# A change to a kernel

A Trainium2 kernel in raw Bass for eight cores. Each change is traced through the code before it is run; then its result is given, and at the end why.

## The inputs

From the reference program:

~~~python
kernel_name = 'mk_dlrm_tower_d1_rec_r8_55c258'
~~~

The reference program's inputs, by name, type and shape, before any split over the cores:

~~~text
r_dense_features: float32 [2048, 128]
ids: int32 [2048, 26]
tbl_0: float32 [12500, 128]
tbl_1: float32 [1250, 128]
tbl_2: float32 [1000, 128]
tbl_3: float32 [12500, 128]
tbl_4: float32 [1250, 128]
tbl_5: float32 [1250, 128]
tbl_6: float32 [1000, 128]
tbl_7: float32 [125000, 128]
tbl_8: float32 [1000, 128]
tbl_9: float32 [1000, 128]
tbl_10: float32 [12500, 128]
tbl_11: float32 [1000, 128]
tbl_12: float32 [1250, 128]
tbl_13: float32 [1000, 128]
tbl_14: float32 [12500, 128]
tbl_15: float32 [1000, 128]
tbl_16: float32 [1250, 128]
tbl_17: float32 [1000, 128]
tbl_18: float32 [12500, 128]
tbl_19: float32 [1000, 128]
tbl_20: float32 [1000, 128]
tbl_21: float32 [12500, 128]
tbl_22: float32 [12500, 128]
tbl_23: float32 [12500, 128]
tbl_24: float32 [1250, 128]
tbl_25: float32 [1250, 128]
W_top1: float32 [607, 512]
b_top1: float32 [512]
W_top2: float32 [512, 256]
b_top2: float32 [256]
W_top3: float32 [256, 1]
~~~

## The kernel

This version passes the check below. Lines that stand in the diff are not repeated here, as marked.

~~~python
import concourse.bass as bass
from concourse import mybir
from contextlib import ExitStack
F32 = mybir.dt.float32
F32R = mybir.dt.float32r
I32 = mybir.dt.int32
ALU = mybir.AluOpType
ACT = mybir.ActivationFunctionType
CORES = 8
BATCH = 2048
P = 128
ROWS = BATCH // CORES
TILES = ROWS // P
TABLES = 26
# ... lines 15 to 31 stand in the diff
COLS = 7
BLOCK = 64
BLOCKS = ROWS // BLOCK
BLOCKS_OF_TILE = P // BLOCK
PER_BLOCK = len(GATHERED) * BLOCK // P
QUAD = 4
QUADS = -(-PER_BLOCK // QUAD)
GATHER_FEATURES = P // BLOCK
GROUP = P // STRIP
SEQ = BLOCK // GROUP
# ... lines 42 to 50 stand in the diff
            return ctx.enter_context(nc.sbuf_tensor(name, shape, dt))
        def pb(name, shape):
# ... lines 53 to 61 stand in the diff
        raw = sb("raw", [P, RAW, SEL, P])
        table_lo = sb("table_lo", [P, HELD, PARTED, P], F32R)
        table_hi = sb("table_hi", [P, HELD, PARTED, P], F32R)
        sel_rows = sb("sel_rows", [SEL, ROWS + SEL], I32)
# ... lines 66 to 80 stand in the diff
        h2 = sb("h2", [P, K2, ROWS])
        y_sb = sb("y_sb", [1, ROWS])
        blank = sb("blank", [P, P], F32R)
        blank_out = sb("blank_out", [P, 1])
        ps = [pb(f"ps{i}", [P, 2, 4 * P]) for i in range(3)]
        ps_t = [pb(f"ps_t{i}", [P, QUAD, P]) for i in range(QUADS)]
        def pair_bank(k):
# ... lines 88 to 95 stand in the diff
            return slice(P * u, P * (u + 1))
# ... lines 97 to 104 stand in the diff
        padded = sem("padded")
        row_idx_ready = sem("row_idx_ready")
        first_row_ready = sem("first_row_ready")
        sel_rows_ready = sem("sel_rows_ready")
        ids_spread = sem("ids_spread")
        act_idx_ready = sem("act_idx_ready")
        dve_idx_ready = sem("dve_idx_ready")
        act_one_hot_ready = sem("act_one_hot_ready")
        dve_one_hot_ready = sem("dve_one_hot_ready")
# ... lines 114 to 119 stand in the diff
        dve_sel_out = sem("dve_sel_out")
        transposed = sem("transposed")
        act_quads_out = sem("act_quads_out")
        dve_quads_out = sem("dve_quads_out")
        dense_out = sem("dense_out")
        w1_ready = sem("w1_ready")
        gram_ready = sem("gram_ready")
        act_products = sem("act_products")
        dve_products = sem("dve_products")
        layer1 = sem("layer1")
        h1_ready = sem("h1_ready")
        layer2 = sem("layer2")
        act_h2_ready = sem("act_h2_ready")
        dve_h2_ready = sem("dve_h2_ready")
        layer3 = sem("layer3")
        y_ready = sem("y_ready")
        y_out = sem("y_out")
        def act_quads(k, q):
            return QUADS * k + q + 1 if k < BLOCKS_OF_TILE else QUADS * BLOCKS_OF_TILE + k - BLOCKS_OF_TILE + q
        def dve_quads(k):
            return k - BLOCKS_OF_TILE + 1
        def gathers_of(q):
            return range(QUAD * q, min(QUAD * (q + 1), PER_BLOCK))
        def quad_slots(k, q):
            first = 1 + SEL + GATHER_FEATURES * QUAD * q
            last = first + GATHER_FEATURES * len(gathers_of(q))
# ... lines 146 to 153 stand in the diff
            return pair_bank(k).rearrange("p (f n) -> p f n", n=ROWS)[:, :, samples.start:samples.stop]
        def strip(i):
            return slice(STRIP * i, STRIP * (i + 1))
        def own_products(k, i, j):
            first = SLOTS * (i % 2) + COLS * j
            places = ps[k % 2][strip(i), :, 0:SEQ // 2 * PAIR_COLS].rearrange("a b (q m) -> a b q m", m=PAIR_COLS)
            return places[:, :, :, first:first + COLS].rearrange("a b q c -> a c b q")
        def product_strip(k, i, j):
            first = BLOCK * k + SEQ * i
            return products[strip(j), :, first:first + SEQ].rearrange("a c (b q) -> a c b q", b=2)
        ACT_STRIPS, DVE_STRIPS = range(0, GROUP // 2), range(GROUP // 2, GROUP)
        block = ctx.enter_context(nc.Block())
# ... lines 166 to 183 stand in the diff
        @block.gpsimd
        def _(pool):
            def gather(k, g):
                at = PER_BLOCK * k + g
                pool.indirect_dma_start(
                    rows[:, k, g, :], None, joined_table,
                    bass.IndirectOffsetOnAxis(row_idx[:, at:at + 1], 0)).then_inc(gathered[k][g // QUAD], 16)
            def pad_et(k, g):
                samples = slice(BLOCK * k + BLOCK * g // PER_BLOCK, BLOCK * k + BLOCK * (g + 1) // PER_BLOCK)
                pool.memset(et[:, samples, FEATS:STRIP], 0.0).then_inc(padded, 1)
# ... lines 194 to 201 stand in the diff
        def _(pe):
            def spread_ids(k):
                for i in range(2):
# ... lines 205 to 214 stand in the diff
                        pe.wait_ge(act_one_hot_ready, s + 1)
                    if 2 * k >= PARTED:
                        pe.wait_ge(chunks_in[s], 16)
                        for f in (2 * k, 2 * k + 1):
# ... lines 219 to 233 stand in the diff
                    pe.wait_ge(act_quads_out, act_quads(k - 1, q))
                elif k > BLOCKS_OF_TILE and q == 0:
                    pe.wait_ge(dve_quads_out, dve_quads(k - 1))
                elif k > BLOCKS_OF_TILE:
                    pe.wait_ge(act_quads_out, act_quads(k - 1, q))
                for g in gathers_of(q):
                    last = nc.tensor.transpose(ps_t[q][:, g - QUAD * q, :], rows[:, k, g, :], ident)
                last.then_inc(transposed, 1)
            def gram(k):
                if k == 0:
                    pe.wait_ge(dense_out, 1)
# ... lines 245 to 251 stand in the diff
                if k >= BLOCKS_OF_TILE:
                    pe.wait_ge(dve_quads_out, dve_quads(k))
                if k >= 2:
                    pe.wait_ge(act_products, k - 1)
                    pe.wait_ge(dve_products, k - 1)
                for q in range(SEQ):
                    for p in range(2):
                        first = BLOCK * k + 2 * SEQ * p + 2 * q
                        both = et[:, first:first + 2, :]
                        place = slice(q % (SEQ // 2) * PAIR_COLS, (q % (SEQ // 2) + 1) * PAIR_COLS)
# ... lines 262 to 292 stand in the diff
                if u == 0:
                    pe.wait_ge(dve_quads_out, dve_quads(BLOCKS - 1))
                else:
                    pe.wait_ge(y_ready, u)
                for k, h2_ready in enumerate((act_h2_ready, dve_h2_ready)):
                    pe.wait_ge(h2_ready, u + 1)
                    last = nc.tensor.matmul(y_bank(u), w3_sb[:, k:k + 1], h2[:, k, tile(u)], start=(k == 0), stop=(k == K2 - 1))
                last.then_inc(layer3, 1)
            def keep_warm(count):
                zeros_moving = blank.rearrange("p (o b) -> p o b", o=1).broadcast_to([P, 4, P])
                for _ in range(count):
                    nc.tensor.matmul(ps_t[0][:, :, :], blank[:, :], zeros_moving, start=True, stop=True)
            pe.wait_ge(zeros, 1)
            keep_warm(5)
# ... lines 307 to 339 stand in the diff
        def _(act):
# ... lines 341 to 353 stand in the diff
                    act.wait_ge(consts_in, 16)
                    act.wait_ge(act_idx_ready, len(ACT_SHIFTS))
                else:
                    act.wait_ge(act_one_hot_ready, s)
                if s >= HOTS:
                    act.wait_ge(stepped, s - HOTS + 1)
                nc.scalar.activation(squares[:, :], pair_idx(k), ACT.Square, bias=minus_chunk[:, s:s + 1]).then_inc(squares_ready, 1)
                act.wait_ge(squares_ready, s + 1)
                nc.scalar.activation(one_hot[:, s % HOTS, 2 * k:2 * k + 2, :].rearrange("p f n -> p (f n)"), squares[:, :],
                                     ACT.Relu, bias=1.0, scale=-1.0).then_inc(act_one_hot_ready, 1)
            def keep_selected(k, samples):
                act.wait_ge(selected[k], 1)
                nc.scalar.copy(sel_slots(k, samples), sel_sums(k, samples)).then_inc(act_sel_out, 1)
            def keep_dense():
                act.wait_ge(dense_in, 16)
                nc.scalar.copy(et[:, :, 0].rearrange("a (m q i) -> a m i q", q=SEQ, i=2),
                               dense[:, :].rearrange("a (m i q) -> a m i q", i=2, q=SEQ)).then_inc(dense_out, 1)
            def keep_quad(k, q):
                act.wait_ge(transposed, QUADS * k + q + 1)
                nc.scalar.copy(quad_slots(k, q), quad_features(q)).then_inc(act_quads_out, 1)
            def keep_products(k):
                act.wait_ge(gram_ready, k + 1)
                for i in ACT_STRIPS:
                    for j in range(GROUP):
# ... lines 378 to 424 stand in the diff
                elif s == 0:
# ... lines 426 to 440 stand in the diff
            def keep_quad(k, q):
                dve.wait_ge(transposed, QUADS * k + q + 1)
                nc.vector.tensor_copy(quad_slots(k, q), quad_features(q)).then_inc(dve_quads_out, 1)
            def keep_products(k):
                dve.wait_ge(gram_ready, k + 1)
                for i in DVE_STRIPS:
                    for j in range(GROUP):
                        last = nc.vector.tensor_copy(product_strip(k, i, j), own_products(k, i, j))
# ... lines 449 to 484 stand in the diff
    import concourse.bacc as bacc
    from concourse.bass_utils import run_bass_kernel_spmd
    nc = bacc.Bacc("TRN2", target_bir_lowering=False, num_devices=1)
    w_top1 = np.asarray(inputs["W_top1"])
    a, b = np.triu_indices(FEATS, k=1)
    slot = np.argsort(SLOT_FEATURES)
    low, high = np.minimum(slot[a], slot[b]), np.maximum(slot[a], slot[b])
    w_pairs = np.zeros((P, COLS, H1), w_top1.dtype)
# ... lines 493 to 532 stand in the diff
~~~

## The check

Each version is built for the chip and then run in the instruction-level simulator with its race detector on. The run must end, and the outputs must be finite and agree with the reference within bounds. A version can fail by a data race, a semaphore race, a deadlock, NaN or inf, wrong values, a read of memory that it has not written, or a refusal by the build. The simulator fills memory that was never written with NaN and refuses most reads of bytes that still belong to an earlier tile.

## Change 1, to the kernel above

~~~diff
--- before.py
+++ after.py
@@ -15,17 +15,22 @@
 FEATS = TABLES + 1
 SIZES = [12500, 1250, 1000, 12500, 1250, 1250, 1000, 125000, 1000, 1000, 12500, 1000, 1250,
          1000, 12500, 1000, 1250, 1000, 12500, 1000, 1000, 12500, 12500, 12500, 1250, 1250]
-SELECTED = [t for t in range(TABLES) if SIZES[t] <= 8 * P]
+EIGHTS = [t for t in range(TABLES) if SIZES[t] <= 8 * P]
+TENS = [t for t in range(TABLES) if 8 * P < SIZES[t] <= 10 * P][:2]
+SELECTED = TENS + EIGHTS
 GATHERED = [t for t in range(TABLES) if t not in SELECTED]
 SEL = len(SELECTED)
 PAIRS = SEL // 2
 CHUNKS = [-(-SIZES[t] // P) for t in SELECTED]
-STEPS = [(c, sum(c < n for n in CHUNKS)) for c in list(range(min(CHUNKS), max(CHUNKS))) + list(range(min(CHUNKS)))]
+STEPS = min(CHUNKS)
+EXTRA = max(CHUNKS) - STEPS
+LARGE = len(TENS)
 WHOLE = 2
 PARTED = SEL - WHOLE
-RAW, HELD, HOTS = 4, 3, 3
-PIECE = 640
+RAW, HELD, HOTS = 4, 2, 3
 DVE_PAIRS = PAIRS - 1
+SECOND_LOT = 2
+LOTS = 2
 SLOT_FEATURES = [0] + [1 + t for t in SELECTED + GATHERED]
 SLOTS = 28
 STRIP = 32
@@ -42,9 +47,8 @@
 PAIR_COLS = 2 * SLOTS
 H1, H2 = 512, 256
 K1, K2 = H1 // P, H2 // P
-W1_STEPS = COLS + 2
-W_PIECE = 512
-def dlrm(nc, x, ids, sel_ids, joined_table, chunks, consts, weights, y):
+W_PIECE = 1536
+def dlrm(nc, x, ids, sel_ids, joined_table, chunks, extra, consts, dense_weights, weights, y):
     ctx = ExitStack()
     with ctx:
         def sb(name, shape, dt=F32):
@@ -53,9 +57,9 @@
             return ctx.enter_context(nc.psum_tensor(name, shape, F32))
         def sem(name):
             return ctx.enter_context(nc.semaphore(name))
-        idx = sb("idx", [P, 1 + 2 * BLOCKS * PER_BLOCK], I32)
-        base_idx = idx[:, 1:].rearrange("p (i g) -> p i g", i=2)
-        first_row = sb("first_row", [P, 1])
+        idx = sb("idx", [P, 2 + 2 * BLOCKS * PER_BLOCK], I32)
+        base_idx = idx[:, 2:].rearrange("p (i g) -> p i g", i=2)
+        first_rows = sb("first_rows", [P, 2])
         row_idx = sb("row_idx", [P, BLOCKS * PER_BLOCK], I32)
         rows = sb("rows", [P, BLOCKS, PER_BLOCK, P])
         et = sb("et", [P, ROWS, STRIP])
@@ -66,15 +70,20 @@
         sel_rows_r = sb("sel_rows_r", [SEL, ROWS + SEL], F32R)
         sel_idx = sb("sel_idx", [P, SEL, ROWS])
         one_hot = sb("one_hot", [P, HOTS, SEL, ROWS], F32R)
+        raw_extra = sb("raw_extra", [P, EXTRA, LARGE, P])
+        extra_lo = sb("extra_lo", [P, EXTRA, LARGE, P], F32R)
+        extra_hi = sb("extra_hi", [P, EXTRA, LARGE, P], F32R)
+        extra_hot = sb("extra_hot", [P, EXTRA, LARGE, ROWS], F32R)
         squares = sb("squares", [P, 2 * ROWS])
-        consts_sb = sb("consts_sb", [P, P + CHUNKS[0] + K1 + 2 * K2])
+        consts_sb = sb("consts_sb", [P, P + STEPS + K1 + 2 * K2])
         ident = consts_sb[:, 0:P]
-        minus_chunk = consts_sb[:, P:P + CHUNKS[0]]
-        b1_sb, b2_sb, w3_sb = (consts_sb[:, P + CHUNKS[0] + first:P + CHUNKS[0] + last]
+        minus_chunk = consts_sb[:, P:P + STEPS]
+        b1_sb, b2_sb, w3_sb = (consts_sb[:, P + STEPS + first:P + STEPS + last]
                                for first, last in ((0, K1), (K1, K1 + K2), (K1 + K2, K1 + 2 * K2)))
-        w_sb = sb("w_sb", [P, W1_STEPS * H1 + K1 * H2])
-        w1 = w_sb[:, 0:W1_STEPS * H1].rearrange("p (c n) -> p c n", n=H1)
-        w2_sb = w_sb[:, W1_STEPS * H1:W1_STEPS * H1 + K1 * H2].rearrange("p (k n) -> p k n", n=H2)
+        w_dense = sb("w_dense", [P, 2, H1])
+        w_rest = sb("w_rest", [P, COLS * H1 + K1 * H2])
+        w1 = w_rest[:, 0:COLS * H1].rearrange("p (c n) -> p c n", n=H1)
+        w2_sb = w_rest[:, COLS * H1:COLS * H1 + K1 * H2].rearrange("p (k n) -> p k n", n=H2)
         dense = sb("dense", [P, ROWS])
         products = sb("products", [P, COLS, ROWS])
         h1 = sb("h1", [P, K1, ROWS])
@@ -88,8 +97,15 @@
             return ps[k // 2][:, k % 2, :]
         def table_sums(f):
             return pair_bank(f // 2)[:, ROWS * (f % 2):ROWS * (f % 2 + 1)]
-        def layer_bank(h):
-            return ps[2][:, h % 2, 0:P]
+        def first_layer(u, h):
+            return ps[2][:, u, P * h:P * h + P]
+        def second_layer(u, h):
+            return ps[u][:, h, 0:P]
+        def first_row(k):
+            kind = int(2 * k < LARGE)
+            return first_rows[:, kind:kind + 1]
+        def lots_done(s):
+            return LOTS + s
         def y_bank(u):
             return ps_t[0][0:1, u, :]
         def tile(u):
@@ -97,8 +113,10 @@
         idx_in = sem("idx_in")
         sel_rows_in = sem("sel_rows_in")
         consts_in = sem("consts_in")
-        chunks_in = [sem(f"chunks_in{s}") for s in range(len(STEPS))]
+        chunks_in = [sem(f"chunks_in{s}") for s in range(STEPS)]
+        extra_in = sem("extra_in")
         dense_in = sem("dense_in")
+        dense_weights_in = sem("dense_weights_in")
         weights_in = sem("weights_in")
         gathered = [[sem(f"gathered{k}_{q}") for q in range(QUADS)] for k in range(BLOCKS)]
         zeros = sem("zeros")
@@ -114,6 +132,9 @@
         squares_ready = sem("squares_ready")
         hi_ready = sem("hi_ready")
         lo_ready = sem("lo_ready")
+        extra_hi_ready = sem("extra_hi_ready")
+        extra_lo_ready = sem("extra_lo_ready")
+        extra_hot_ready = sem("extra_hot_ready")
         stepped = sem("stepped")
         selected = [sem(f"selected{k}") for k in range(PAIRS)]
         act_sel_out = sem("act_sel_out")
@@ -146,8 +167,10 @@
             return et[:, BLOCK * k:BLOCK * (k + 1), first:last].rearrange("p n f -> p f n")
         def quad_features(q):
             return ps_t[q][:, 0:len(gathers_of(q)), :].rearrange("p g (i n) -> p (g i) n", n=BLOCK)
-        ACT_PARTS = [(k, range(0, ROWS)) for k in (PAIRS - 1, 0, 1)]
-        DVE_PARTS = [(k, range(P * u, P * (u + 1))) for u in range(TILES) for k in range(2, PAIRS - 1)]
+        FIRST_TILE, SECOND_TILE, BOTH = range(0, P), range(P, ROWS), range(0, ROWS)
+        ACT_PARTS = [(5, BOTH), (2, BOTH), (1, BOTH)]
+        DVE_PARTS = [(4, BOTH), (3, FIRST_TILE), (0, FIRST_TILE), (0, SECOND_TILE), (3, SECOND_TILE)]
+        LAST_ORDER = (5, 4, 2, 3, 1, 0)
         def sel_slots(k, samples):
             return et[:, samples.start:samples.stop, 1 + 2 * k:3 + 2 * k].rearrange("p n f -> p f n")
         def sel_sums(k, samples):
@@ -166,18 +189,16 @@
         @block.sync
         def _(sp):
             sp.dma_start(idx[:, :], ids).then_inc(idx_in, 16)
-            sp.dma_start(sel_rows[:, :], sel_ids).then_inc(sel_rows_in, 16)
-            for s, (c, count) in enumerate(STEPS):
+            for s in range(STEPS):
                 if s >= RAW:
                     sp.wait_ge(stepped, s - RAW + 1)
-                pieces = raw[:, s % RAW, 0:count, :].rearrange("p f d -> p (f d)")
-                sp.dma_start(pieces.rearrange("p (i e) -> p i e", i=chunks[s].shape[0]),
-                             chunks[s].rearrange("i p e -> p i e")).then_inc(chunks_in[s], 16)
-                if s == 0:
-                    sp.dma_start(consts_sb[:, :], consts).then_inc(consts_in, 16)
-                elif s == RAW - 1:
+                sp.dma_start(raw[:, s % RAW, :, :].rearrange("p f d -> p (f d)"), chunks[s]).then_inc(chunks_in[s], 16)
+                if s == RAW - 1:
                     sp.dma_start(dense[:, :], x).then_inc(dense_in, 16)
-            sp.dma_start(w_sb.rearrange("p (i e) -> p i e", e=W_PIECE), weights.rearrange("i p e -> p i e")).then_inc(weights_in, 16)
+                    sp.dma_start(raw_extra.rearrange("p c f d -> p (c f d)"), extra).then_inc(extra_in, 16)
+                elif s == RAW:
+                    sp.dma_start(w_dense.rearrange("p c n -> p (c n)"), dense_weights).then_inc(dense_weights_in, 16)
+            sp.dma_start(w_rest.rearrange("p (i e) -> p i e", e=W_PIECE), weights.rearrange("i p e -> p i e")).then_inc(weights_in, 16)
             sp.wait_ge(y_ready, TILES)
             sp.dma_start(y.rearrange("b o -> o b"), y_sb[:, :]).then_inc(y_out, 16)
             sp.wait_ge(y_out, 16)
@@ -194,8 +215,9 @@
             pool.wait_ge(row_idx_ready, 1)
             for k in range(BLOCKS):
                 for g in range(PER_BLOCK):
-                    if PER_BLOCK * k + g > 0:
-                        pool.wait_ge(padded, PER_BLOCK * k + g)
+                    n = PER_BLOCK * k + g
+                    if n > 0:
+                        pool.wait_ge(padded, n)
                     gather(k, g)
                     pad_et(k, g)
         @block.tensor
@@ -205,10 +227,12 @@
                     last = nc.tensor.matmul(table_sums(2 * k + i), sel_rows_r[:, ROWS + 2 * k + i:ROWS + 2 * k + i + 1].broadcast_to([SEL, P]),
                                             sel_rows_r[:, 0:ROWS], start=True, stop=True)
                 last.then_inc(ids_spread, 1)
+            def split_products(f, hi, lo, hots, opens, ends):
+                nc.tensor.matmul(table_sums(f), hi, hots, start=(opens and f % 2 == 0), stop=False)
+                return nc.tensor.matmul(table_sums(f), lo, hots, start=False, stop=(ends and f % 2 == 1))
             def select(s):
-                ends = s == len(STEPS) - 1
-                pe.wait_ge(lo_ready, s + 1)
-                for k in [PAIRS - 1] + list(range(PAIRS - 1)) if ends else range(PAIRS):
+                ends = s == STEPS - 1
+                for k in LAST_ORDER if ends else [PAIRS - 1] + list(range(PAIRS - 1)):
                     if k < DVE_PAIRS:
                         pe.wait_ge(dve_one_hot_ready, DVE_PAIRS * s + k + 1)
                     else:
@@ -219,15 +243,21 @@
                             last = nc.tensor.matmul(table_sums(f), raw[:, s % RAW, f, :], one_hot[:, s % HOTS, f, :].bitcast(F32),
                                                     start=(s == 0 and f % 2 == 0), stop=(ends and f % 2 == 1))
                     else:
+                        pe.wait_ge(lo_ready, 1 if s == 0 and k < SECOND_LOT else lots_done(s))
                         for f in (2 * k, 2 * k + 1):
-                            nc.tensor.matmul(table_sums(f), table_hi[:, s % HELD, f, :], one_hot[:, s % HOTS, f, :],
-                                             start=(s == 0 and f % 2 == 0), stop=False)
-                            last = nc.tensor.matmul(table_sums(f), table_lo[:, s % HELD, f, :], one_hot[:, s % HOTS, f, :],
-                                                    start=False, stop=(ends and f % 2 == 1))
-                    if ends:
+                            last = split_products(f, table_hi[:, s % HELD, f, :], table_lo[:, s % HELD, f, :],
+                                                  one_hot[:, s % HOTS, f, :], s == 0, ends and f >= LARGE)
+                    if ends and 2 * k >= LARGE:
                         last.then_inc(selected[k], 1)
                 if not ends:
                     last.then_inc(stepped, 1)
+            def select_extra():
+                pe.wait_ge(extra_lo_ready, 1)
+                for c in range(EXTRA):
+                    pe.wait_ge(extra_hot_ready, c + 1)
+                    for f in range(LARGE):
+                        last = split_products(f, extra_hi[:, c, f, :], extra_lo[:, c, f, :], extra_hot[:, c, f, :], False, c == EXTRA - 1)
+                last.then_inc(selected[0], 1)
             def transpose_quad(k, q):
                 pe.wait_ge(gathered[k][q], 16 * len(gathers_of(q)))
                 if 1 <= k <= BLOCKS_OF_TILE:
@@ -245,7 +275,7 @@
                 pe.wait_ge(padded, PER_BLOCK * (k + 1))
                 if k == 0:
                     pe.wait_ge(act_sel_out, len(ACT_PARTS))
-                    pe.wait_ge(dve_sel_out, len(DVE_PARTS) // TILES)
+                    pe.wait_ge(dve_sel_out, len(DVE_PARTS) - 1)
                 elif k == 1:
                     pe.wait_ge(dve_sel_out, len(DVE_PARTS))
                 pe.wait_ge(act_quads_out, act_quads(k, QUADS - 1))
@@ -262,31 +292,32 @@
                         last = nc.tensor.matmul(ps[k % 2][2 * STRIP * p:2 * STRIP * (p + 1), q // (SEQ // 2), place],
                                                 both.rearrange("a n s -> a (n s)"), both[:, :, 0:SLOTS], start=True, stop=True)
                 last.then_inc(gram_ready, 1)
+            def layer_1_dense():
+                pe.wait_ge(act_sel_out, 1)
+                pe.wait_ge(dve_sel_out, 1)
+                pe.wait_ge(w1_ready, 1)
+                for h in range(K1):
+                    for u in range(TILES):
+                        nc.tensor.matmul(first_layer(u, h), w_dense[:, 0, P * h:P * h + P], dense[:, tile(u)], start=(h == 0), stop=False)
             def layer_1(u, h):
                 if u == 0 and h == 0:
                     pe.wait_ge(weights_in, 16)
-                    pe.wait_ge(w1_ready, 1)
-                elif h == 0:
-                    pe.wait_ge(act_h2_ready, u)
-                elif h == 1 and u > 0:
-                    pe.wait_ge(dve_h2_ready, u)
-                elif h >= 2:
-                    pe.wait_ge(h1_ready, K1 * u + h - 1)
-                nc.tensor.matmul(layer_bank(h), w1[:, COLS, P * h:P * h + P], dense[:, tile(u)], start=True, stop=False)
                 if h == 0:
                     pe.wait_ge(act_products, BLOCKS_OF_TILE * (u + 1))
                     pe.wait_ge(dve_products, BLOCKS_OF_TILE * (u + 1))
                 for c in range(COLS):
-                    last = nc.tensor.matmul(layer_bank(h), w1[:, c, P * h:P * h + P], products[:, c, tile(u)],
-                                            start=False, stop=(c == COLS - 1))
-                last.then_inc(layer1, 1)
+                    last = nc.tensor.matmul(first_layer(u, h), w1[:, c, P * h:P * h + P], products[:, c, tile(u)],
+                                            start=False, stop=(h == K1 - 1 and c == COLS - 1))
+                if h == K1 - 1:
+                    last.then_inc(layer1, 1)
             def layer_2(u):
+                pe.wait_ge(act_products, BLOCKS_OF_TILE + u + 1)
+                pe.wait_ge(dve_products, BLOCKS_OF_TILE + u + 1)
                 for h in range(K2):
-                    pe.wait_ge(h1_ready, K1 * u + 3 + h)
                     for k in range(K1):
-                        if h == 0 and k == K1 - 1:
-                            pe.wait_ge(h1_ready, K1 * u + K1)
-                        last = nc.tensor.matmul(layer_bank(h), w2_sb[:, k, P * h:P * h + P], h1[:, k, tile(u)],
+                        if h == 0:
+                            pe.wait_ge(h1_ready, K1 * u + k + 1)
+                        last = nc.tensor.matmul(second_layer(u, h), w2_sb[:, k, P * h:P * h + P], h1[:, k, tile(u)],
                                                 start=(k == 0), stop=(k == K1 - 1))
                     last.then_inc(layer2, 1)
             def layer_3(u):
@@ -307,33 +338,36 @@
             pe.wait_ge(sel_rows_ready, 1)
             for k in range(PAIRS):
                 spread_ids(k)
-            keep_warm(5)
-            for s in range(len(STEPS)):
+            keep_warm(4)
+            for s in range(STEPS):
                 select(s)
-                if s in (2, 3):
-                    transpose_quad(0, s - 2)
-                elif s in (5, 6):
-                    transpose_quad(1, s - 5)
+                if s in (1, 2):
+                    transpose_quad(0, s - 1)
+                elif s in (4, 5):
+                    transpose_quad(1, s - 4)
+            select_extra()
+            transpose_quad(2, 0)
+            layer_1_dense()
+            transpose_quad(2, 1)
             gram(0)
             gram(1)
-            transpose_quad(2, 0)
-            transpose_quad(2, 1)
+            gram(2)
+            transpose_quad(3, 0)
             layer_1(0, 0)
-            gram(2)
+            transpose_quad(3, 1)
             layer_1(0, 1)
-            transpose_quad(3, 0)
+            gram(3)
             layer_1(0, 2)
             layer_1(0, 3)
-            transpose_quad(3, 1)
-            gram(3)
-            layer_2(0)
-            layer_3(0)
             for h in range(K1):
                 layer_1(1, h)
+            layer_2(0)
             layer_2(1)
+            layer_3(0)
             layer_3(1)
-        DVE_SHIFTS = (1, 2, 3)
-        ACT_SHIFTS = [k for k in range(PAIRS) if k not in DVE_SHIFTS]
+        DVE_SHIFTS = (1, 3)
+        ACT_SHIFTS = (0, 2, 4, PAIRS - 1)
+        FIRST_LOTS = (slice(0, 2 * SECOND_LOT), slice(2 * SECOND_LOT, PARTED))
         def pair_idx(k):
             return sel_idx[:, 2 * k:2 * k + 2, :].rearrange("p f n -> p (f n)")
         @block.scalar
@@ -341,13 +375,18 @@
             def shift_ids(k):
                 act.wait_ge(ids_spread, k + 1)
                 act.wait_ge(first_row_ready, 1)
-                nc.scalar.activation(pair_idx(k), pair_bank(k), ACT.Identity, bias=first_row[:, :]).then_inc(act_idx_ready, 1)
+                nc.scalar.activation(pair_idx(k), pair_bank(k), ACT.Identity, bias=first_row(k)).then_inc(act_idx_ready, 1)
+            def round_lot(lot):
+                act.wait_ge(chunks_in[0], 16)
+                nc.scalar.copy(table_hi[:, 0, lot, :], raw[:, 0, lot, :]).then_inc(hi_ready, 1)
             def round_tables(s):
-                count = min(STEPS[s][1], PARTED)
                 act.wait_ge(chunks_in[s], 16)
                 if s >= HELD:
                     act.wait_ge(stepped, s - HELD + 1)
-                nc.scalar.copy(table_hi[:, s % HELD, 0:count, :], raw[:, s % RAW, 0:count, :]).then_inc(hi_ready, 1)
+                nc.scalar.copy(table_hi[:, s % HELD, :, :], raw[:, s % RAW, 0:PARTED, :]).then_inc(hi_ready, 1)
+            def round_extra():
+                act.wait_ge(extra_in, 16)
+                nc.scalar.copy(extra_hi[:, :, :, :], raw_extra[:, :, :, :]).then_inc(extra_hi_ready, 1)
             def make_one_hots(s):
                 k = PAIRS - 1
                 if s == 0:
@@ -378,47 +417,51 @@
                         last = nc.scalar.copy(product_strip(k, i, j), own_products(k, i, j))
                 last.then_inc(act_products, 1)
             def relu_1(u, h):
-                act.wait_ge(layer1, K1 * u + h + 1)
-                nc.scalar.activation(h1[:, h, tile(u)], layer_bank(h), ACT.Relu, bias=b1_sb[:, h:h + 1]).then_inc(h1_ready, 1)
+                act.wait_ge(layer1, u + 1)
+                nc.scalar.activation(h1[:, h, tile(u)], first_layer(u, h), ACT.Relu, bias=b1_sb[:, h:h + 1]).then_inc(h1_ready, 1)
             def relu_2(u):
                 act.wait_ge(layer2, K2 * u + 1)
-                nc.scalar.activation(h2[:, 0, tile(u)], layer_bank(0), ACT.Relu, bias=b2_sb[:, 0:1]).then_inc(act_h2_ready, 1)
+                nc.scalar.activation(h2[:, 0, tile(u)], second_layer(u, 0), ACT.Relu, bias=b2_sb[:, 0:1]).then_inc(act_h2_ready, 1)
+            act.dma_start(sel_rows[:, :], sel_ids).then_inc(sel_rows_in, 16)
+            act.dma_start(consts_sb[:, :], consts).then_inc(consts_in, 16)
             act.wait_ge(zeros, 1)
             nc.scalar.activation(blank_out[:, :], blank[:, 0:1].bitcast(F32), ACT.Relu)
-            shift_ids(0)
-            round_tables(0)
-            shift_ids(PAIRS - 1)
-            for s in range(len(STEPS)):
+            for k in ACT_SHIFTS:
+                shift_ids(k)
+            make_one_hots(0)
+            for lot in FIRST_LOTS:
+                round_lot(lot)
+            round_tables(1)
+            for s in range(1, STEPS):
                 make_one_hots(s)
-                if s + 1 < len(STEPS):
+                if s + 1 < STEPS:
                     round_tables(s + 1)
                 if s == 1:
                     keep_dense()
-                elif s in (3, 4):
-                    keep_quad(0, s - 3)
-                elif s in (6, 7):
-                    keep_quad(1, s - 6)
+                elif s == 4:
+                    round_extra()
+                if s in (2, 3):
+                    keep_quad(0, s - 2)
+                elif s in (5, 6):
+                    keep_quad(1, s - 5)
             for k, samples in ACT_PARTS:
                 keep_selected(k, samples)
+            keep_quad(2, 1)
             keep_products(0)
             keep_products(1)
-            keep_quad(2, 1)
-            relu_1(0, 0)
             keep_products(2)
-            relu_1(0, 1)
-            relu_1(0, 2)
-            relu_1(0, 3)
             keep_quad(3, 1)
             keep_products(3)
+            for u in range(TILES):
+                for h in range(K1):
+                    relu_1(u, h)
             relu_2(0)
-            for h in range(K1):
-                relu_1(1, h)
             relu_2(1)
         @block.vector
         def _(dve):
             def shift_ids(k):
                 dve.wait_ge(ids_spread, k + 1)
-                nc.vector.tensor_scalar(pair_idx(k), pair_bank(k), first_row[:, :], None, ALU.add).then_inc(dve_idx_ready, 1)
+                nc.vector.tensor_scalar(pair_idx(k), pair_bank(k), first_row(k), None, ALU.add).then_inc(dve_idx_ready, 1)
             def make_one_hots(s, k):
                 if s == 0 and k in DVE_SHIFTS:
                     dve.wait_ge(dve_idx_ready, DVE_SHIFTS.index(k) + 1)
@@ -426,15 +469,28 @@
                     dve.wait_ge(act_idx_ready, ACT_SHIFTS.index(k) + 1)
                 if s >= HOTS and k == 0:
                     dve.wait_ge(stepped, s - HOTS + 1)
-                nc.vector.tensor_scalar(one_hot[:, s % HOTS, 2 * k:2 * k + 2, :], sel_idx[:, 2 * k:2 * k + 2, :], float(STEPS[s][0]),
+                nc.vector.tensor_scalar(one_hot[:, s % HOTS, 2 * k:2 * k + 2, :], sel_idx[:, 2 * k:2 * k + 2, :], float(s),
                                         None, ALU.is_equal).then_inc(dve_one_hot_ready, 1)
+            def rest_of_lot(n, lot):
+                dve.wait_ge(hi_ready, n + 1)
+                nc.vector.tensor_tensor(table_lo[:, 0, lot, :], raw[:, 0, lot, :], table_hi[:, 0, lot, :].bitcast(F32),
+                                        ALU.subtract).then_inc(lo_ready, 1)
             def rest_of_tables(s):
-                count = min(STEPS[s][1], PARTED)
-                dve.wait_ge(hi_ready, s + 1)
+                dve.wait_ge(hi_ready, lots_done(s))
                 if s >= HELD:
                     dve.wait_ge(stepped, s - HELD + 1)
-                nc.vector.tensor_tensor(table_lo[:, s % HELD, 0:count, :], raw[:, s % RAW, 0:count, :],
-                                        table_hi[:, s % HELD, 0:count, :].bitcast(F32), ALU.subtract).then_inc(lo_ready, 1)
+                nc.vector.tensor_tensor(table_lo[:, s % HELD, :, :], raw[:, s % RAW, 0:PARTED, :],
+                                        table_hi[:, s % HELD, :, :].bitcast(F32), ALU.subtract).then_inc(lo_ready, 1)
+            def rest_of_extra():
+                dve.wait_ge(extra_hi_ready, 1)
+                nc.vector.tensor_tensor(extra_lo[:, :, :, :], raw_extra[:, :, :, :], extra_hi[:, :, :, :].bitcast(F32),
+                                        ALU.subtract).then_inc(extra_lo_ready, 1)
+            def make_extra_one_hots(c):
+                nc.vector.tensor_scalar(extra_hot[:, c, :, :], sel_idx[:, 0:LARGE, :], float(STEPS + c), None,
+                                        ALU.is_equal).then_inc(extra_hot_ready, 1)
+            def add_dense_weights():
+                dve.wait_ge(dense_weights_in, 16)
+                nc.vector.tensor_tensor(w_dense[:, 0, :], w_dense[:, 0, :], w_dense[:, 1, :], ALU.add).then_inc(w1_ready, 1)
             def keep_selected(k, samples):
                 dve.wait_ge(selected[k], 1)
                 nc.vector.tensor_copy(sel_slots(k, samples), sel_sums(k, samples)).then_inc(dve_sel_out, 1)
@@ -449,36 +505,47 @@
                 last.then_inc(dve_products, 1)
             def relu_2(u):
                 dve.wait_ge(layer2, K2 * (u + 1))
-                nc.vector.tensor_scalar(h2[:, 1, tile(u)], layer_bank(1), b2_sb[:, 1:2], 0.0, ALU.add, ALU.max).then_inc(dve_h2_ready, 1)
+                nc.vector.tensor_scalar(h2[:, 1, tile(u)], second_layer(u, 1), b2_sb[:, 1:2], 0.0, ALU.add, ALU.max).then_inc(dve_h2_ready, 1)
             def keep_y(u):
                 dve.wait_ge(layer3, u + 1)
                 nc.vector.tensor_copy(y_sb[:, tile(u)], y_bank(u)).then_inc(y_ready, 1)
             nc.vector.memset(blank[:, :].bitcast(F32), 0.0).then_inc(zeros, 1)
             dve.wait_ge(idx_in, 16)
             nc.vector.tensor_tensor(row_idx[:, :], base_idx[:, 0, :], base_idx[:, 1, :], ALU.add).then_inc(row_idx_ready, 1)
-            nc.vector.tensor_copy(first_row[:, :], idx[:, 0:1]).then_inc(first_row_ready, 1)
+            nc.vector.tensor_copy(first_rows[:, :], idx[:, 0:2]).then_inc(first_row_ready, 1)
             dve.wait_ge(sel_rows_in, 16)
             nc.vector.tensor_copy(sel_rows_r[:, :], sel_rows[:, :]).then_inc(sel_rows_ready, 1)
             dve.wait_ge(first_row_ready, 1)
             for k in DVE_SHIFTS:
                 shift_ids(k)
-            for s in range(len(STEPS)):
+            for k in range(DVE_PAIRS):
+                make_one_hots(0, k)
+            make_one_hots(1, 0)
+            make_one_hots(1, 1)
+            for n, lot in enumerate(FIRST_LOTS):
+                rest_of_lot(n, lot)
+            for k in range(2, DVE_PAIRS):
+                make_one_hots(1, k)
+            rest_of_tables(1)
+            for s in range(2, STEPS):
                 rest_of_tables(s)
                 for k in range(DVE_PAIRS):
                     make_one_hots(s, k)
+            rest_of_extra()
+            for c in range(EXTRA):
+                make_extra_one_hots(c)
+            add_dense_weights()
             for k, samples in DVE_PARTS:
                 keep_selected(k, samples)
-            dve.wait_ge(weights_in, 16)
-            nc.vector.tensor_tensor(w1[:, COLS, :], w1[:, COLS, :], w1[:, COLS + 1, :], ALU.add).then_inc(w1_ready, 1)
+            keep_quad(2, 0)
             keep_products(0)
             keep_products(1)
-            keep_quad(2, 0)
             keep_products(2)
             keep_quad(3, 0)
             keep_products(3)
             relu_2(0)
+            relu_2(1)
             keep_y(0)
-            relu_2(1)
             keep_y(1)
 def kernel(**inputs):
     import numpy as np
@@ -493,40 +560,40 @@
     w_pairs[STRIP * (high // COLS) + low, high % COLS] = w_top1[P:P + len(a)]
     w_dense = np.stack([w_top1[0:P], w_top1[P + len(a):]], axis=1)
     w_top2 = np.asarray(inputs["W_top2"]).reshape(K1, P, H2).swapaxes(0, 1)
-    weights = np.concatenate([part.reshape(P, -1) for part in (w_pairs, w_dense, w_top2)], axis=1)
+    weights = np.concatenate([part.reshape(P, -1) for part in (w_pairs, w_top2)], axis=1)
     weights = weights.reshape(P, -1, W_PIECE).swapaxes(0, 1)
     p = np.arange(P)
     small = [np.asarray(inputs[n]).reshape(-1, P).T for n in ("b_top1", "b_top2", "W_top3")]
-    consts = np.concatenate([np.eye(P), np.tile(-np.arange(CHUNKS[0]), (P, 1)), *small], axis=1).astype(np.float32)
+    consts = np.concatenate([np.eye(P), np.tile(-np.arange(STEPS), (P, 1)), *small], axis=1).astype(np.float32)
     def to_gather(per_row):
         per = per_row.reshape(BLOCKS, BLOCK, PER_BLOCK, 2).transpose(3, 1, 0, 2)
         return np.ascontiguousarray(per.reshape(P, BLOCKS * PER_BLOCK))
     starts = np.cumsum([0] + [SIZES[t] for t in GATHERED[:-1]])
     bases = to_gather(np.tile(starts, (ROWS, 1)).astype(np.int32))
-    shared = {"weights": weights, "consts": consts,
+    shared = {"weights": weights, "dense_weights": w_dense.reshape(P, -1), "consts": consts,
               "joined": np.concatenate([np.asarray(inputs[f"tbl_{t}"]) for t in GATHERED], axis=0)}
     tables = []
     for f in range(SEL):
         padded = np.zeros((CHUNKS[f] * P, P), w_top1.dtype)
         padded[:SIZES[SELECTED[f]]] = np.asarray(inputs[f"tbl_{SELECTED[f]}"])
         tables.append(padded.reshape(P, CHUNKS[f], P))
-    for s, (c, count) in enumerate(STEPS):
-        chunk = np.stack([tables[f][:, c] for f in range(count)], axis=1).reshape(P, -1)
-        shared[f"chunk_{s}"] = chunk.reshape(P, -1, min(PIECE, chunk.shape[1])).swapaxes(0, 1)
+    for s in range(STEPS):
+        shared[f"chunk_{s}"] = np.stack([table[:, s] for table in tables], axis=1).reshape(P, -1)
+    shared["extra"] = np.stack([table[:, STEPS:] for table in tables[:LARGE]], axis=2).reshape(P, -1)
     shared = {k: np.ascontiguousarray(v) for k, v in shared.items()}
     ids, x = np.asarray(inputs["ids"]), np.asarray(inputs["r_dense_features"])
     cores = []
     for c in range(CORES):
         mine = slice(ROWS * c, ROWS * (c + 1))
         x_mine = x[mine].reshape(2 * BLOCKS, SEQ, 2, P).transpose(3, 0, 2, 1).reshape(P, ROWS)
-        to_index = [-CHUNKS[0] * p[:, None].astype(np.int32), to_gather(ids[mine][:, GATHERED]), bases]
+        to_index = [*(-n * p[:, None].astype(np.int32) for n in (STEPS, max(CHUNKS))), to_gather(ids[mine][:, GATHERED]), bases]
         by_table = [ids[mine][:, SELECTED].T, np.eye(SEL, dtype=np.int32)]
         cores.append({"x": np.ascontiguousarray(x_mine), "ids": np.concatenate(to_index, axis=1),
                       "sel_ids": np.concatenate(by_table, axis=1), **shared})
     ap = {k: nc.dram_tensor(k, v.shape, mybir.dt.from_np(v.dtype), kind="ExternalInput").ap() for k, v in cores[0].items()}
     y = nc.dram_tensor("y", (ROWS, 1), F32, kind="ExternalOutput").ap()
-    dlrm(nc, ap["x"], ap["ids"], ap["sel_ids"], ap["joined"], [ap[f"chunk_{s}"] for s in range(len(STEPS))],
-         ap["consts"], ap["weights"], y)
+    dlrm(nc, ap["x"], ap["ids"], ap["sel_ids"], ap["joined"], [ap[f"chunk_{s}"] for s in range(STEPS)],
+         ap["extra"], ap["consts"], ap["dense_weights"], ap["weights"], y)
     results = run_bass_kernel_spmd(nc, cores, core_ids=list(range(CORES))).results
     places = np.concatenate([r["y"] for r in results], axis=0)
     return np.ascontiguousarray(places.reshape(-1, 2, SEQ).swapaxes(1, 2).reshape(BATCH, 1))
~~~

### Trace

1. Hunks in order.
- Constants: `SELECTED = TENS + EIGHTS`, `STEPS` becomes an integer, `EXTRA`, `LARGE`, `HELD` 3→2, `SECOND_LOT`, `LOTS`; `W_PIECE` 1536.
- Buffers: `idx` two leading columns, `first_rows`, four `extra` buffers, `consts_sb` width, `w_sb` split into `w_dense` and `w_rest`.
- Bank helpers: `first_layer`, `second_layer`, `first_row(k)`, `lots_done`.
- Semaphores: `extra_in`, `dense_weights_in`, three `extra_*_ready`.
- `ACT_PARTS`, `DVE_PARTS`, `LAST_ORDER`.
- SP loads; `sel_rows` and `consts_sb` now loaded from ACT.
- PE: `select`, `select_extra`, `layer_1_dense`, `layer_1`, `layer_2`, new order.
- ACT and DVE: lots, extras, new order.
- Host: weights, chunks, extra, index columns.

2. Sizes. Ten tables hold 1000 rows; TENS is [1, 4]. So SEL=12, PAIRS=6, CHUNKS=[10,10,8,...], STEPS=8, EXTRA=2, LARGE=2, PARTED=10, DVE_PAIRS=5. GATHERED has 14, PER_BLOCK=7, QUADS=2, with 4 and 3 gathers. `quad_slots` gives 13..20 and 21..26, ending at FEATS=27, where the pads begin. Banks: `ps` three tensors of 2 banks, `ps_t` two of 1 bank, total 8. Pairs 0..5 fill exactly the six `ps` banks.

3. Host layouts. A padded table reshaped (P, n, P) puts row r at partition r//n, chunk r%n. `first_row(k)` has kind 1 only for k=0. The columns are `-n*p` for n in (8, 10), so column 1 is -10p. Pair 0 is thus compared with 0..7 and then `float(STEPS + c)` = 8, 9. `extra` stacks two [P,2,P] arrays at axis 2, giving [P,c,f,P], as `raw_extra` expects. Chunks are [P,1536], equal to 12*128. `weights`: 7*512+4*256=4608=3*1536, matching `w_rest`. `w_dense` is [P,1024], matching. `idx` is 2+28+28=58 columns. Shapes agree.

4. SBUF bytes per partition. rows 14336, et 32768, raw 24576, tables 20480, sel_rows pair 2144, sel_idx 12288, one_hot 36864, extras 2048+4096+4096, squares 2048, w_dense 4096, w_rest 18432, dense 1024, products 7168, h1 and h2 6144, y_sb 1024, small ones about 1.5 KB. About 195 KB decimal, against about 212,800 usable. No space fault.

5. Id spread and shifts. Does PE reopen a pair bank while a shift still reads it? `select(0)` starts with k=5 behind `act_one_hot_ready` 1, whose maker waited `act_idx_ready` 4. For k=0,2,4 DVE waits indices 1,2,3 of ACT_SHIFTS (0,2,4,5); for k=1,3 `dve_idx_ready` 1,2. Each bank is read before it is reopened. ACT reads banks 0,2,4,5 and DVE 1,3: disjoint. Ids now reach 1249 through F32R. The Trainium skill does not say how many bits F32R keeps; 1249 needs 11 significant bits where 999 needs 10. A small risk remains on exactness.

6. Counters of the table split. `round_lot` brings `hi_ready` to 1, 2; `round_tables(1)` to 3; `lots_done(s)`=2+s gives 3 at s=1, 9 at s=7. `lo_ready` follows the same. PE at s=0 uses 1 for k<2 (f 0..3, lot 0 is 0:4) and 2 for k=2..4 (lot 4:10). DVE one-hot counts come in order: 1..5, then (1,0)=6, (1,1)=7, lots, 8..10, then 11 on. `5*s+k+1` matches.

7. Slot reuse. With HELD=2, step s waits `stepped` s-1, the completion of step s-2, which used the same slot. s=2 waits 1; s=7 waits 6. PE's step had itself waited for `lo_ready`, so the DVE read of `table_hi` and `raw` is also finished. Raw: s=4 waits 1, s=7 waits 4. `one_hot` slots wait s-2. TensorE completes matmuls in program order per the Trainium skill's TensorE page, so one increment on the last matmul covers the step.

8. Does this tighter ring deadlock? ACT before its loop: shifts, hot 0, lots, `round_tables(1)`. At s=1 it makes hot 1 and waits `stepped` 1; `select(0)` needs hot 0, both lots and DVE hots 1..5, all already possible. At s=4: hot 4, `round_tables(5)` waits `stepped` 4, from `select(3)`, which needs hot 3. At s=2 `keep_quad(0,0)` waits `transposed` 1, made after `select(1)`. At s=5 `keep_quad(1,0)` waits 3, after `select(4)`, whose `transpose_quad(1,0)` waited `act_quads_out` 1. `extra_in` and `dense_in` start at s=3 on SP with no step gate. No cycle.

9. PSUM flags in `select`. The even table of a pair at s=0 has start and clears the bank's bits; the odd one then overwrites. For pair 0, step 7 leaves the group unstopped, and `select_extra` adds with start False, stopping at c=1, f=1. `selected[0]` is incremented only there; `selected[1..5]` in step 7. `extra_lo_ready` implies the hi copy and the DMA; `extra_hot_ready` is 1, 2. Counts meet.

10. `layer_1_dense` is the boldest move: it writes banks 4 and 5 before the grams. `act_sel_out` 1 is pair 5 BOTH and `dve_sel_out` 1 is pair 4 BOTH, so both banks are drained. Is `dense` in SBUF without `dense_out` waited for? ACT waited `dense_in` in `keep_dense` before incrementing `act_sel_out`. `w1_ready` covers the added dense weights. Start is set at h=0 for each u, so h=1..3 overwrite cleared columns; `layer_1` then adds with start False and nothing else opens those banks.

11. Grams. `gram(0)` writes banks 0,1 after ACT 3 parts (pairs 5,2,1) and DVE 4 (4 both, 3 first, 0 first, 0 second): bank 0 is drained and the first tile complete. `gram(1)` waits for 5, freeing bank 3 and completing the second tile. Parallel reads pair banks 5/4, 2/3, 1/0 and waits keep PE out. `gram(2)` waits products 1; `gram(3)` products 2, with quad counts 6 and 2.

12. Tail order. `keep_quad(2,1)` waits `transposed` 6, after `layer_1_dense`, which needs only first parts: no cycle. `transpose_quad(3,0)` waits `dve_quads_out` 1, `transpose_quad(3,1)` waits ACT 5. `keep_quad(3,*)` waits 7, 8, both before `gram(3)`. `layer_1(1,0)` waits products 4. `relu_1(0,·)` reads bank 4 after `layer1` 1 while PE writes bank 5 or 0.

13. `layer_2(0)` uses banks 0,1 after products 3, the last read of `ps[0]`; `layer_2(1)` banks 2,3 after 4. `h1_ready` 4u+k+1 is waited for at h=0. ACT reads h=0's bank and DVE h=1's. `layer_3(1)` waits `y_ready` 1; DVE does `relu_2(1)` before `keep_y(0)`, and `relu_2(1)` needs only `layer_2(1)`, which precedes `layer_3(0)`. It closes.

14. ACT-issued loads: `sel_rows_in` is waited by DVE, `consts_in` by ACT at s=0; PE's `ident` follows `act_one_hot_ready`. `b2_sb` on DVE follows through `h1_ready` and `layer2`.

15. Weighing: no fault found. The riskiest access is `layer_1_dense` into banks 4 and 5, closed by `pe.wait_ge(dve_sel_out, 1)` with part (4, BOTH) first and its ACT counterpart. Residual doubt lies in F32R exactness for ids above 1023 and in unprinted lines. The forecast is a pass.

Verdict before the run: it passes the check (chance of passing: 88 in 100).

### Result

The version passed the check. It also gave the right result on a Trainium2 chip.

## Why change 1 passed

A near version failed with a data race:

~~~text
PsumBankConflict: PSUM bank conflict (core 0): Activation READ(ps2) and the earlier DVE READ(ps2) both use PSUM bank 4, partitions 0-31, and nothing orders them: the earlier instruction is DVE instruction #100 and engine Activation is only synchronized with DVE instructions through #90.
[cut]
~~~

From that version to this one:

~~~diff
--- before.py
+++ after.py
@@ -149,6 +149,5 @@
         dve_products = sem("dve_products")
         layer1 = sem("layer1")
-        act_h1_ready = sem("act_h1_ready")
-        dve_h1_ready = sem("dve_h1_ready")
+        h1_ready = sem("h1_ready")
         layer2 = sem("layer2")
         act_h2_ready = sem("act_h2_ready")
@@ -317,8 +316,6 @@
                 for h in range(K2):
                     for k in range(K1):
-                        if h == 0 and k % 2 == 0:
-                            pe.wait_ge(act_h1_ready, K1 // 2 * u + k // 2 + 1)
-                        elif h == 0:
-                            pe.wait_ge(dve_h1_ready, K1 // 2 * u + k // 2 + 1)
+                        if h == 0:
+                            pe.wait_ge(h1_ready, K1 * u + k + 1)
                         last = nc.tensor.matmul(second_layer(u, h), w2_sb[:, k, P * h:P * h + P], h1[:, k, tile(u)],
                                                 start=(k == 0), stop=(k == K1 - 1))
@@ -422,5 +419,5 @@
             def relu_1(u, h):
                 act.wait_ge(layer1, u + 1)
-                nc.scalar.activation(h1[:, h, tile(u)], first_layer(u, h), ACT.Relu, bias=b1_sb[:, h:h + 1]).then_inc(act_h1_ready, 1)
+                nc.scalar.activation(h1[:, h, tile(u)], first_layer(u, h), ACT.Relu, bias=b1_sb[:, h:h + 1]).then_inc(h1_ready, 1)
             def relu_2(u):
                 act.wait_ge(layer2, K2 * u + 1)
@@ -457,5 +454,5 @@
             keep_products(3)
             for u in range(TILES):
-                for h in range(0, K1, 2):
+                for h in range(K1):
                     relu_1(u, h)
             relu_2(0)
@@ -507,7 +504,4 @@
                         last = nc.vector.tensor_copy(product_strip(k, i, j), own_products(k, i, j))
                 last.then_inc(dve_products, 1)
-            def relu_1(u, h):
-                dve.wait_ge(layer1, u + 1)
-                nc.vector.tensor_scalar(h1[:, h, tile(u)], first_layer(u, h), b1_sb[:, h:h + 1], 0.0, ALU.add, ALU.max).then_inc(dve_h1_ready, 1)
             def relu_2(u):
                 dve.wait_ge(layer2, K2 * (u + 1))
@@ -550,7 +544,4 @@
             keep_quad(3, 0)
             keep_products(3)
-            for u in range(TILES):
-                for h in range(1, K1, 2):
-                    relu_1(u, h)
             relu_2(0)
             relu_2(1)
~~~

The easiest place to break is the first-layer drain. Change 1 puts all four 128-column results of a tile in one bank: `return ps[2][:, u, P * h:P * h + P]`. For u=0 that is bank 4, for u=1 bank 5. One `layer1` increment per tile then releases all four at once, so readers on two engines would share a bank.

The near version did that: ACT ran `for h in range(0, K1, 2)` and DVE ran `for h in range(1, K1, 2)`, both waiting only for `layer1`. The message reports Activation READ(ps2) and DVE READ(ps2) on bank 4, partitions 0-31, unordered. The DVE compute instructions counted from 1 bear this out: #90 is `keep_quad(3, 0)`, whose count `gram(3)` waits for before `layer1` reaches 1, #91 to #98 are the copies of `keep_products(3)`, and #100 is DVE's `relu_1(0, 3)`. The message does not print which of ACT's u=0 copies it met. Disjoint columns do not help. The Trainium skill's PSUM page counts two engines on one bank × quadrant as a collision, reads against reads included, and the message applies this.

Here `for h in range(K1): relu_1(u, h)` stands only on ACT, and DVE has no `relu_1`. DVE's earlier read of bank 4, part `(4, BOTH)`, is ordered by `pe.wait_ge(dve_sel_out, 1)` and then `layer1`. The second layer still uses both engines, but on separate banks: `second_layer(u, 0)` for ACT and `second_layer(u, 1)` for DVE. The product copies share banks but take different 32-partition strips.

The trace in hindsight. The forecast was right. Steps 10, 12 and 13 carry it: 10 drains banks 4 and 5 before `layer_1_dense`, 12 orders the bank 4 reads after `layer1` 1, and 13 gives ACT and DVE separate second-layer banks. Step 12 tests the first-layer reads only against PE; it does not say that ACT and DVE may not both read a bank there with nothing ordering them, which is what the near version shows. The passing result settles step 5's doubt about ids up to 1249 through F32R for the tested inputs, in the simulator and, by its separate result, on the chip. It also settles the doubt about unprinted lines in step 15, for those runs.

To carry over. When a change packs several matmul outputs into one PSUM bank and releases them with one increment, check that only one engine drains that bank in each 32-partition quadrant, or that a wait orders the drains.
